# A change to a kernel

A Trainium2 kernel in raw Bass. Each change is traced through the code before it is run; then its result is given, and at the end why.

## The inputs

From the reference program:

~~~python
kernel_name = 'mk_adj_preln_d2_adj_r2_9d2d4d'
~~~

The reference program's inputs, by name, type and shape:

~~~text
x: float32 [8192, 128]
adj: float32 [8192, 8192]
L0_gnn_W: float32 [128, 128]
L0_gnn_b: float32 [128]
L1_gnn_w_par: float32 [256]
L1_gnn_b_par: float32 [1]
L1_gnn_w_chi: float32 [256]
L1_gnn_b_chi: float32 [1]
~~~

## The kernel

This version passes the check below. Parts that the changes do not touch are left out, as marked.

~~~python
import concourse.bass as bass
from concourse import mybir
from contextlib import ExitStack
F32 = mybir.dt.float32
F32R = mybir.dt.float32r
U32 = mybir.dt.uint32
ALU = mybir.AluOpType
ACT = mybir.ActivationFunctionType
AX = mybir.AxisListType.X
P = 128
KT = 4
B = P * KT
LN_EPS = 1e-5
ARTANH_MAX = 1.0 - 1e-7
MIN_NORM_SQ = 1e-30
MAX_NORM = 1.0 - 1e-5
SERIES_SQ = 0.0625
RSQRT_SEED = 0x5F3759DF
class Segment:
    def __init__(self, G, n, items, blocks, a_use, turned):
        self.G, self.n, self.items, self.blocks = G, n, items, blocks
        self.prods = [i for i in items if i[3]]
        self.nprod = len(self.prods)
        self.a_use, self.turned = dict(a_use), dict(turned)
def last_of(n, o):
    return min(o, n - 1)
class Panel:
    def __init__(self, phase, G, index):
        self.phase, self.G, self.index = phase, G, index
        self.segments = []
def plan_panels(NB):
    PASS_ORDER = {1: list(range(NB)), 2: [0, 1] + list(range(NB - 1, 1, -1))}
    panels = []
    blocks = index = slot = 0
    a_use = dict.fromkeys(range(4), 0)
    turned = dict.fromkeys(range(4), 0)
    for phase in (1, 2):
        for G in PASS_ORDER[phase]:
            pan = Panel(phase, G, index)
            if phase == 1:
                mixed = min(G, NB - G) // 2
                only_sums = (NB - G - 2 * mixed) // 4
                s0, m0 = NB - 4 * only_sums, G
                todo = [(only_sums, [(s0 + i, 4, False) for i in range(4)]),
                        (mixed, [(0, 2, True), (m0, 2, False), (1, 2, True), (m0 + 1, 2, False)])]
                quads, rest = divmod(G - 2 * mixed, 4)
                todo.append((quads, [(2 * mixed + i, 4, True) for i in range(4)]))
                if rest:
                    todo.append((1, [(G - rest + i, 0, True) for i in range(rest)]
                                 + [(m0 + 2 * mixed + i, 0, False) for i in range(4 - rest)]))
            else:
                quads, rest = divmod(NB - G, 4)
                todo = [(1, [(G + i, 0, True) for i in range(rest)])] if rest else []
                todo.append((min(quads, 1), [(G + rest + i, 0, True) for i in range(4)]))
                todo.append((quads - 1, [(G + rest + 4 + i, 4, True) for i in range(4)]))
            for n, what in todo:
                if n < 1:
                    continue
                items = [((slot + i) % 4, *w) for i, w in enumerate(what)]
                seg = Segment(G, n, items, blocks, a_use, turned)
                pan.segments.append(seg)
                slot += len(items)
                blocks += n * seg.nprod
                for b, _, _, multiplied in items:
                    a_use[b] += n
                    turned[b] += n * multiplied
            pan.multiplies = any(g.nprod for g in pan.segments)
            pan.blocks_end = blocks
            index += pan.multiplies
            panels.append(pan)
    return panels, turned
def gnn_kernel(nc, x, adj, W0, b0, w_par, b_par, w_chi, b_chi, out, x1_dram, t_dram):
    N, D = x.shape
    NB = N // B
    NT = N // P
    assert D == P and NB == 16
    adj_v = adj.rearrange("(g m p) (h c) -> g h p m c", m=KT, p=P, c=B)
    x_v = x.rearrange("(g m p) d -> g p m d", m=KT, p=P)
# ... lines 79 to 81 left out
    panels, turned_all = plan_panels(NB)
    pass1 = [p for p in panels if p.phase == 1]
    pass2 = [p for p in panels if p.phase == 2]
    pairs = [p.G // 2 * 2 for p in pass2[::2]]
    ctx = ExitStack()
    with ctx:
        def sb(name, shape, dt=F32):
            return ctx.enter_context(nc.sbuf_tensor(name, shape, dt))
        def sem(name):
            return ctx.enter_context(nc.semaphore(name))
# ... lines 92 to 94 left out
        ablk = sb("ablk", [P, 4, KT, B])
# ... lines 96 to 106 left out
        WT = sb("WT", [P, P])
# ... lines 108 to 127 left out
        T = ctx.enter_context(nc.psum_tensor("T", [P, 3, 2, B], F32))
        acc = [ctx.enter_context(nc.psum_tensor(f"acc{i}", [P, B], F32)) for i in range(2)]
        TQ = [T[:, k // 2, k % 2, :] for k in range(KT)]
        U = T[:, 2, 0, :]
        V = T[:, 2, 1, :]
# ... lines 133 to 195 left out
        PAIRS = NB // 2
        def each_run(eng, seg, body):
            if seg.n > 1:
                with eng.Fori(0, seg.n) as j:
                    body(j)
            else:
                body(0)
        def positions(G):
            for i in range(NB // 2):
                yield i, (i + 1) % (NB // 2), i % 2, G * (NB // 4) + i // 2, G * 30 + 4 * i
        UNITS_G = 30
        TAIL_UNIT = UNITS_G * NB
        TAIL_USE = NB * (NB // 4)
        @block.sync
        def _(sp):
            def load_x(g):
                sp.dma_start(x_buf[:, g % 2, :].rearrange("p (m d) -> p m d", m=KT), x_v[g]).then_inc(x_loaded[g % 2], 16)
            load_x(0)
            for pan in pass1:
                G = pan.G
                for seg in pan.segments:
                    def run(j):
                        for b, H0, step, multiplied in seg.items:
                            sp.wait_ge(rowsummed_dve[b], seg.a_use[b] + 1 + j)
                            sp.sem_inc(sp_turns, 1)
                            sp.wait_ge(rowsummed_act[b], 2 * seg.a_use[b] + 1 + 2 * j)
                            sp.sem_inc(sp_turns, 1)
                            sp.wait_ge(transposed[b], seg.turned[b] + 1 + (j if multiplied else 0))
                            sp.dma_start(ablk[:, b, :, :], adj_v[G, H0 + step * j]).then_inc(a_loaded[b], 16)
                    each_run(sp, seg, run)
                    if seg is pan.segments[0] and G + 1 < NB:
                        if G >= 1:
                            sp.wait_ge(centred, G)
                        load_x(G + 1)
            for q, pan in enumerate(pass2):
                G = pan.G
                for n, seg in enumerate(pan.segments):
                    def run(j):
                        for b, H0, step, _ in seg.items:
                            if q == n == 0:
                                sp.wait_ge(rowsummed_dve[b], 4 * NB + 1)
                                sp.wait_ge(rowsummed_act[b], 8 * NB + 1)
                            sp.wait_ge(transposed[b], seg.turned[b] + 1 + j)
                            sp.dma_start(ablk[:, b, :, :], adj_v[G, H0 + step * j]).then_inc(a_loaded[b], 16)
                    each_run(sp, seg, run)
                if q % 2:
                    p = q // 2
                    if p:
                        sp.wait_ge(x1_stored, 16 * p)
                        sp.wait_ge(norm_start, p)
                    else:
                        sp.wait_ge(centred, NB)
                    load_x(pairs[p])
                    load_x(pairs[p] + 1)
            for s in range(4):
                sp.wait_ge(transposed[s], turned_all[s] + 1)
            def tile_of(a):
                return a.rearrange("p (m d) -> p m d", m=KT)
            def load_pair(G, H, slot, last_unit):
                sp.wait_ge(turned, last_unit + 6)
                sp.wait_ge(chi_done, last_unit + 6)
                if H is None:
                    sp.dma_start(ablk[:, 2 * slot + 1, :, :], adj_v[G, G]).then_inc(pair_loaded[slot], 32)
                    sp.wait_ge(unit_used, last_unit + 6)
                    sp.dma_start(tile_of(tg[slot][:, 0, :]), t_v[G]).then_inc(pair_t_loaded[slot], 32)
                else:
                    sp.dma_start(ablk[:, 2 * slot + 1, :, :], adj_v[H, G]).then_inc(pair_loaded[slot], 16)
                    sp.dma_start(ablk[:, 2 * slot, :, :], adj_v[G, H]).then_inc(pair_loaded[slot], 16)
# ... lines 264 to 266 left out
            with sp.Fori(0, NB) as G:
                for i, r, slot, _, unit in positions(G):
                    load_pair(G, (G + r) % NB if r else None, slot, unit - (5 if i else 3))
            for g in range(NB // 2):
                load_pair(g, g + NB // 2, g % 2, TAIL_UNIT + 4 * g - (5 if g else 3))
            sp.wait_ge(par_sig, TAIL_UNIT + 2 * NB)
            for g in range(NB):
# ... lines 274 to 279 left out
        def _(pe):
# ... lines 281 to 288 left out
            def u_parts(p):
                pe.wait_ge(z_done, 2 * p + 2)
                if p:
                    pe.wait_ge(sv_read, 7 * p)
                for g, bank in ((pairs[p], U), (pairs[p] + 1, V)):
                    for k in range(KT):
                        c = slice(k * P, (k + 1) * P)
                        mm = nc.tensor.matmul(bank[:, c], outT[:, g * B + k * P:g * B + (k + 1) * P], WT[:, :],
                                              start=True, stop=True)
                    mm.then_inc(u_done, 1)
            def turn_t(p):
                pe.wait_ge(t_ready, p + 1)
                pe.wait_ge(u_read, 2 * p + 2)
                for s, bank in ((0, U), (1, V)):
                    for k in range(KT):
                        c = slice(k * P, (k + 1) * P)
                        mm = nc.tensor.transpose(bank[:, c], t_buf[:, s, c], ident[:, :])
                    mm.then_inc(sv_ready, 1)
            def score_vectors(p, spare):
                tT = [outT[:, g * B:(g + 1) * B] for g in (pairs[p], pairs[p] + 1)]
                pe.wait_ge(sv_read, 7 * p + 2)
                pe.wait_ge(z_done, min(2 * p + 3, NB))
                nc.tensor.matmul(U[:, :], w_left_rep[:, 0, :], tT[0], start=True, stop=True).then_inc(sv_ready, 1)
                nc.tensor.matmul(V[:, :], w_left_rep[:, 0, :], tT[1], start=True, stop=True).then_inc(sv_ready, 1)
                nc.tensor.matmul(spare[:, :], w_left_rep[:, 1, :], tT[0], start=True, stop=True).then_inc(sv_ready, 1)
                pe.wait_ge(sv_read, 7 * p + 3)
                nc.tensor.matmul(U[:, :], w_left_rep[:, 1, :], tT[1], start=True, stop=True).then_inc(sv_ready, 1)
                pe.wait_ge(sv_read, 7 * p + 4)
                for s in range(2):
                    for k in range(KT):
                        c = 2 * (s * KT + k)
                        mm = nc.tensor.matmul(V[:, c:c + 2], tT[s][:, k * P:(k + 1) * P], w_right[:, :],
                                              start=True, stop=True)
                mm.then_inc(sv_ready, 1)
            def turn0(seg, j, t):
                n, k = divmod(t, KT)
                b = seg.prods[n][0]
                if k == 0:
                    pe.wait_ge(a_loaded[b], 16 * (seg.a_use[b] + 1) + 16 * j)
                pe.wait_ge(lo_done, KT * seg.blocks + t + 1 + KT * seg.nprod * j)
                for m in range(KT):
                    mm = nc.tensor.transpose(TQ[k][:, m * P:(m + 1) * P], ablk[:, b, m, k * P:(k + 1) * P], ident[:, :])
                mm.then_inc(turned_tile, 1)
            def multiply0(bank, seg, j, t, start, stop):
                n, k = divmod(t, KT)
                ys = (seg.blocks + n) % 2
# ... lines 335 to 337 left out
                c = slice(k * P, (k + 1) * P)
                mm = nc.tensor.matmul(bank[:, :], y_hi[:, ys, c], at_hi[:, k, :], start=start, stop=False)
                if k == 1:
                    mm.then_inc(transposed[seg.prods[n][0]], 1)
                nc.tensor.matmul(bank[:, :], y_hi[:, ys, c], at_lo[:, k, :], start=False, stop=False)
                nc.tensor.matmul(bank[:, :], y_lo[:, ys, c], at_hi[:, k, :], start=False, stop=stop)\
                    .then_inc(at_used, 1)
            def repetition(bank, seg, j, next_seg, next_j, start=False, stop=False, after_block=None):
                nt = KT * seg.nprod
                for t in range(nt):
                    if t + 2 < nt:
                        turn0(seg, j, t + 2)
                    elif next_seg:
                        turn0(next_seg, next_j, t + 2 - nt)
                    multiply0(bank, seg, j, t, start and t == 0, stop and t == nt - 1)
                    if after_block and t % KT == KT - 1:
                        after_block(t // KT)
            stream0 = [(pan, seg) for pan in panels for seg in pan.segments if seg.nprod]
            turn0(stream0[0][1], 0, 0)
            turn0(stream0[0][1], 0, 1)
            for n, (pan, seg) in enumerate(stream0):
                i, size = pan.index, NB - pan.G
                q = i - (NB - 1)
                bank = acc[i % 2]
                first = n == 0 or stream0[n - 1][0] is not pan
                last = n + 1 == len(stream0) or stream0[n + 1][0] is not pan
                next_seg = stream0[n + 1][1] if n + 1 < len(stream0) else None
                if first:
                    before = 0
                    if i >= 2:
                        if i - 2 < NB - 1:
                            pe.wait_ge(acc_stored, i - 1)
                        else:
                            pe.wait_ge(z_done, i - 2 - (NB - 1) + 1)
                    if pan.phase == 2 and q >= 4:
                        pe.wait_ge(sv_read, 7 * ((q - 4) // 2 + 1))
                def after_block(b):
                    if q >= 2 and q % 2 == 0 and before + b == last_of(size, 1):
                        if q == 2:
                            for s in range(4):
                                pe.wait_ge(rowsummed_act[s], 8 * NB + 1)
                        u_parts(q // 2 - 1)
                    if q >= 3 and q % 2 and before + b == last_of(size, 3):
                        turn_t((q - 3) // 2)
                first_j = 0
                if seg.n > 1:
                    if first:
                        repetition(bank, seg, 0, seg, 1, start=True)
                        first_j = 1
                    if seg.n - 1 > first_j:
                        with pe.Fori(first_j, seg.n - 1) as j:
                            repetition(bank, seg, j, seg, j + 1)
                repetition(bank, seg, seg.n - 1, next_seg, 0, start=first and seg.n == 1, stop=last,
                           after_block=after_block if pan.phase == 2 and seg.n == 1 else None)
                before += seg.nprod * seg.n
                if pan.phase == 2 and q >= 3 and q % 2 and last:
                    score_vectors((q - 3) // 2, acc[(i + 1) % 2])
            u_parts(PAIRS - 1)
            turn_t(PAIRS - 1)
            score_vectors(PAIRS - 1, acc[(i + 1) % 2])
            pe.drain().then_inc(layer0_over, 1)
            pe.wait_ge(layer0_over, 4)
            pe.sem_inc(unit_used, 5)
            outg, outh = acc[0], acc[1]
            def turn(d, slot, blk, half, unit, first_of_use=None):
                if first_of_use is not None:
                    pe.wait_ge(pair_loaded[slot], 32 * first_of_use + 32)
                pe.wait_ge(mixed, unit + 3)
                for k in range(2):
                    for m in range(KT):
                        c = (2 * half + k) * P
                        mm = nc.tensor.transpose(T[:, d % 3, k, m * P:(m + 1) * P], ablk[:, 2 * slot + blk, m, c:c + P],
                                                 ident[:, :])
                mm.then_inc(turned, 1)
            def multiply(d, slot, which, half, unit, bank, start, stop, first_of_use=None):
                if first_of_use is not None:
                    pe.wait_ge(pair_t_loaded[slot], 32 * first_of_use + 32)
                pe.wait_ge(mixed, unit + 6)
                for k in range(2):
                    c = (2 * half + k) * P
                    mm = nc.tensor.matmul(bank[:, :], tg[slot][:, which, c:c + P], mix[:, d % 2, k, :],
                                          start=start and k == 0, stop=stop and k == 1)
                mm.then_inc(unit_used, 1)
            def units_of(d, slot, use, unit0, diagonal):
                if diagonal:
                    for half in range(2):
                        yield d + half, slot, 1, half, use if half == 0 else None, 0, outg, unit0 + half
                else:
                    for v in range(4):
                        o_is_g = v >= 2
                        yield (d + v, slot, 0 if o_is_g else 1, v % 2, use if v == 0 else None,
                               1 if o_is_g else 0, outg if o_is_g else outh, unit0 + v)
            def stream(units, nxt, starts, stops, before):
                for n, (d, slot, blk, half, fu, which, bank, unit) in enumerate(units):
                    if n + 2 < len(units):
                        d2, s2, blk2, half2, fu2, _, _, unit2 = units[n + 2]
                        turn(d2, s2, blk2, half2, unit2, fu2)
                    elif nxt:
                        nxt(n + 2 - len(units))
                    before(n)
                    multiply(d, slot, which, half, unit, bank, starts(n), stops(n), fu)
            turn(0, 0, 1, 0, 0, 0)
            turn(1, 0, 1, 1, 1)
            with pe.Fori(0, NB) as G:
                units = [u for i, r, slot, use, unit0 in positions(G) for u in units_of(4 * i, slot, use, unit0, r == 0)]
                def before(n):
                    if n == 2:
                        pe.wait_ge(outg_added, G + 1)
                    elif n % 4 == 0 and n < 28:
                        pe.wait_ge(outh_added, 7 * G + n // 4 + 1)
                stream(units, lambda v: turn(v, 0, 1, v, UNITS_G * G + UNITS_G + v,
                                             (NB // 4) * G + NB // 4 if v == 0 else None),
                       lambda n: n == 2 or (n % 4 == 0 and n < 28),
                       lambda n: n == UNITS_G - 1 or (n % 4 == 1 and n < 28), before)
            tail = [u for g in range(NB // 2)
                    for u in units_of(4 * g, g % 2, TAIL_USE + g // 2, TAIL_UNIT + 4 * g, False)]
            def before_tail(n):
                g, v = divmod(n, 4)
                if v == 0:
                    pe.wait_ge(outh_added, 7 * NB + g + 1)
                if v == 2:
                    pe.wait_ge(outg_added, NB + g + 1)
# ... lines 460 to 470 left out
        def _(act):
            act.dma_start(W_sb[:, :], W0).then_inc(const_loaded, 16)
            act.dma_start(b_bc[:, :], b0.partition_broadcast(P)).then_inc(const_loaded, 16)
            for c, (w, bb) in enumerate(((w_par, b_par), (w_chi, b_chi))):
                w2 = w.rearrange("(a p o) -> a p o", a=2, o=1)
                act.dma_start(w_left[:, c:c + 1], w2[0]).then_inc(const_loaded, 16)
# ... lines 477 to 484 left out
            def logarithms(p):
                act.wait_ge(ln_in, p + 1)
                nc.scalar.activation(small[:, 21, :], small[:, 20, :], ACT.Ln, bias=1.0, scale=1.0)
                nc.scalar.activation(small[:, 22, :], small[:, 20, :], ACT.Ln, bias=1.0, scale=-1.0).then_inc(ln_out, 1)
            def tT_copies(p):
                for s, bank in ((0, U), (1, V)):
                    act.wait_ge(sv_ready, 7 * p + s + 1)
                    g = pairs[p] + s
                    nc.scalar.copy(outT[:, g * B:(g + 1) * B], bank).then_inc(sv_read, 1)
            def score_copies(p, spare):
                a, b = (slice(g * B, (g + 1) * B) for g in (pairs[p], pairs[p] + 1))
                for n, (to, bank) in enumerate(((left_par_bc[:, a], U), (left_par_bc[:, b], V),
                                                (left_chi_bc[:, a], spare[:, :]), (left_chi_bc[:, b], U))):
                    act.wait_ge(sv_ready, 7 * p + 3 + n)
                    nc.scalar.copy(to, bank).then_inc(sv_read, 1)
                act.wait_ge(sv_ready, 7 * p + 7)
                nc.scalar.copy(right[:, pairs[p] * KT:(pairs[p] + 2) * KT, :],
                               V[:, 0:4 * KT].rearrange("p (k c) -> p k c", c=2)).then_inc(sv_read, 1)
            def acc_copy(pan):
                act.wait_ge(at_used, KT * pan.blocks_end + 5)
                nc.scalar.copy(outT[:, pan.G * B:(pan.G + 1) * B], acc[pan.index % 2][:, :]).then_inc(acc_stored, 1)
            for number, pan in enumerate(panels):
                G, i = pan.G, pan.index
                q = i - (NB - 1)
                if pan.phase == 1 and G >= 2:
                    act.wait_ge(y_done, G - 1)
                before = 0
                for seg in pan.segments:
                    def run(j):
                        prod = 0
                        for n, (b, H0, step, multiplied) in enumerate(seg.items):
                            def high_part(k):
                                h = KT * (seg.blocks + prod) + k + KT * seg.nprod * j
                                act.wait_ge(turned_tile, h + 1)
                                act.wait_ge(at_used, h + 2)
                                nc.scalar.copy(at_hi[:, k, :], TQ[k]).then_inc(hi_done, 1)
                            def row_sum(m):
                                H = H0 + step * j
                                if m == 1:
                                    act.wait_ge(rowsummed_act[b], 2 * seg.a_use[b] + 2 + 2 * j)
                                    act.sem_inc(act_turns, 1)
                                nc.scalar.activation(discard[b], ablk[:, b, m, :], ACT.Copy,
                                                     accum_out=rowparts[:, pan.G % 2, m, bass.ds(H, 1)])\
                                    .then_inc(rowsummed_act[b], 1)
                            if pan.phase == 1:
                                act.wait_ge(a_loaded[b], 16 * (seg.a_use[b] + 1) + 16 * j)
                                act.sem_inc(act_turns, 1)
                            if multiplied:
                                nth = seg.blocks + prod + seg.nprod * j
                                H = H0 + step * j
                                if pan.phase == 1 or pan.G == 0:
                                    act.wait_ge(y_done, H + 1)
                                    act.sem_inc(act_turns, 1)
                                act.wait_ge(at_used, KT * nth + 1)
                                act.sem_inc(act_turns, 1)
                                nc.scalar.copy(y_hi[:, (seg.blocks + prod) % 2, :], y_sb[:, H, :]).then_inc(y_hi_done, 1)
                            for half in range(2):
                                if multiplied:
                                    high_part(2 * half)
                                if pan.phase == 1:
                                    row_sum(half)
                                if multiplied:
                                    high_part(2 * half + 1)
                            prod += multiplied
                            if pan.phase == 2 and seg.n == 1 and q >= 3 and q % 2 and before + n == last_of(NB - G, 3):
                                tT_copies((q - 3) // 2)
                    each_run(act, seg, run)
                    before += seg.n * len(seg.items)
                    if seg is pan.segments[0] and number and panels[number - 1].phase == 1 and panels[number - 1].multiplies:
                        acc_copy(panels[number - 1])
                if pan.phase == 2 and q >= 2:
                    if q % 2:
                        score_copies((q - 3) // 2, acc[(i + 1) % 2])
                    else:
                        logarithms(q // 2 - 1)
            logarithms(PAIRS - 1)
# ... lines 561 to 580 left out
            with act.Fori(0, NB) as G:
                for i, r, slot, use, unit in positions(G):
                    H = (G + r) % NB if r else G
                    d = 4 * i
                    if r:
                        for v in range(2):
                            sigmoids(d + v, H, G, v, unit + v)
                        for v in range(2):
                            sigmoids(d + 2 + v, G, H, v, unit + 2 + v)
                    else:
                        for v in range(2):
                            sigmoids(d + v, G, G, v, unit + v)
# ... lines 593 to 600 left out
                nc.scalar.copy(s_all[:, g, :], T[:, g % 4 // 2, g % 2, :]).then_inc(s_copied, 1)
            act.wait_ge(norm_in, 1)
            nc.scalar.activation(fin[:, 5, :], fin[:, 4, :], ACT.Tanh).then_inc(tanh_out, 1)
        @block.gpsimd
        def _(pool):
            pool.sem_inc(chi_done, 5)
            nc.gpsimd.memset(ident[:, :], 0.0).then_inc(zero_ready, 1)
            pool.wait_ge(zero_ready, 1)
            nc.gpsimd.affine_select(out=ident[:, :], in_=ident[:, :], compare_op=ALU.not_equal, fill=1.0, base=0,
                                    pattern=[[-1, P]], channel_multiplier=1).then_inc(const_ready, 1)
            nc.gpsimd.memset(outT[:, 0:B], 0.0).then_inc(outT_zeroed, 1)
            def centre(g):
                s = g % 2
                pool.wait_ge(mean_ready, g + 1)
                if g >= 2:
                    pool.wait_ge(y_done, g - 1)
                x3 = x_buf[:, s, :].rearrange("p (m d) -> p m d", m=KT)
                c3 = cen_buf[:, s, :].rearrange("p (m d) -> p m d", m=KT)
                nc.gpsimd.tensor_tensor(c3, x3, small[:, s, 0:KT].unsqueeze(2).to_broadcast([P, KT, P]), ALU.subtract)\
                    .then_inc(pool_step, 1)
                pool_steps[0] += 1
                pool.wait_ge(pool_step, pool_steps[0])
                nc.gpsimd.tensor_tensor(sq_buf[:, s, :], cen_buf[:, s, :], cen_buf[:, s, :], ALU.mult).then_inc(centred, 1)
            def y_parts(pan, seg):
                def run(j):
                    for n, (_, H0, step, _) in enumerate(seg.prods):
                        ys = (seg.blocks + n) % 2
                        H = H0 + step * j
                        nth = seg.blocks + n + seg.nprod * j
                        pool.wait_ge(y_hi_done, nth + 1)
                        pool.sem_inc(pool_turns, 1)
                        nc.gpsimd.tensor_tensor(y_lo[:, ys, :], y_sb[:, H, :], y_hi[:, ys, :].bitcast(F32), ALU.subtract)\
                            .then_inc(y_split, 1)
                if seg.nprod:
                    each_run(pool, seg, run)
            centre(0)
            for pan in pass1:
                G = pan.G
                for seg in pan.segments:
                    y_parts(pan, seg)
                if G + 1 < NB:
                    centre(G + 1)
            def pair_rows(v, p):
                return v[pairs[p]:pairs[p] + 2].rearrange("g p m d -> p g m d")
            def buf_rows(buf):
                return buf[:, :, :].rearrange("p g (m d) -> p g m d", m=KT)
            def store_x1(p):
                pool.wait_ge(x1_ready, p + 1)
                pool.dma_start(pair_rows(x1_v, p), buf_rows(x_buf)).then_inc(x1_stored, 16)
            def store_t(p):
                pool.wait_ge(t_ready, p + 1)
                pool.dma_start(pair_rows(t_v, p), buf_rows(t_buf)).then_inc(t_stored, 16)
            def clear(p):
                pool.wait_ge(sv_ready, 7 * p + 7)
                nc.gpsimd.memset(outT[:, pairs[p] * B:(pairs[p] + 2) * B], 0.0).then_inc(outT_zeroed, 1)
            def add_bias(p):
                for s in range(2):
                    pool.wait_ge(x_loaded[s], 16 * (NB // 2 + p + 1))
                    x3 = x_buf[:, s, :].rearrange("p (m d) -> p m d", m=KT)
                    nc.gpsimd.tensor_tensor(x3, x3, b_bc[:, :].unsqueeze(1).to_broadcast([P, KT, P]), ALU.add)\
                        .then_inc(xb_ready, 1)
            for q, pan in enumerate(pass2):
                for n, seg in enumerate(pan.segments):
                    y_parts(pan, seg)
                    if n == 0 and q >= 2 and q % 2 == 0:
                        add_bias(q // 2 - 1)
                        if q >= 4:
                            clear(q // 2 - 2)
                if q >= 2:
                    if q % 2:
                        store_t((q - 3) // 2)
                    else:
                        store_x1(q // 2 - 1)
            add_bias(PAIRS - 1)
            clear(PAIRS - 2)
            store_x1(PAIRS - 1)
            store_t(PAIRS - 1)
            clear(PAIRS - 1)
            pool.wait_ge(x1_stored, 16 * PAIRS)
            pool.wait_ge(t_stored, 16 * PAIRS)
            pool.drain().then_inc(layer0_over, 1)
            pool.wait_ge(layer0_over, 4)
            def times_adj(d, slot, blk, half, unit, use=None):
                if use is not None:
                    pool.wait_ge(pair_loaded[slot], 32 * use + 32)
                pool.wait_ge(chi_sig, unit + 1)
                i = nc.gpsimd.tensor_tensor(chi[:, d % 5, :, :], chi[:, d % 5, :, :],
                                            ablk[:, 2 * slot + blk, 2 * half:2 * half + 2, :], ALU.mult)
                i.then_inc(chi_done, 1)
            with pool.Fori(0, NB) as G:
                for i, r, slot, use, unit in positions(G):
                    if r:
                        for v in range(4):
                            times_adj(4 * i + v, slot, v // 2, v % 2, unit + v, use if v == 0 else None)
                    else:
                        for v in range(2):
                            times_adj(4 * i + v, slot, 1, v, unit + v, use if v == 0 else None)
            for g in range(NB // 2):
                for v in range(4):
                    times_adj(4 * g + v, g % 2, v // 2, v % 2, TAIL_UNIT + 4 * g + v,
                              TAIL_USE + g // 2 if v == 0 else None)
            sq4 = shared[:, 0:N].rearrange("p (g c) -> p g c", c=B)
            pool.wait_ge(outg_added, NB + NB // 2 + 1)
# ... lines 704 to 707 left out
        def _(dve):
            steps = [0]
            def step(i):
                steps[0] += 1
                i.then_inc(dve_step, 1)
                dve.wait_ge(dve_step, steps[0])
            def rsqrt_seed(r, w, a, sh):
                step(nc.vector.tensor_scalar(a[sh].bitcast(U32), w[sh].bitcast(U32), 1, None, ALU.logical_shift_right))
                step(nc.vector.tensor_scalar(r[sh].bitcast(U32), a[sh].bitcast(U32), -1.0, float(RSQRT_SEED), ALU.mult, ALU.add))
            def newton(r, w, a, sh):
                step(nc.vector.tensor_tensor(a[sh], r[sh], r[sh], ALU.mult))
                step(nc.vector.scalar_tensor_tensor(out=a[sh], in0=a[sh], scalar=-0.5, in1=w[sh], op0=ALU.mult, op1=ALU.mult))
                step(nc.vector.scalar_tensor_tensor(out=r[sh], in0=a[sh], scalar=1.5, in1=r[sh], op0=ALU.add, op1=ALU.mult))
            def rows(a):
                return a.rearrange("p (m d) -> p m d", m=KT)
            def wide(a):
                return a.unsqueeze(2).to_broadcast([P, KT, P])
            for s in range(4):
                dve.sem_inc(rowsummed_dve[s], 1)
# ... lines 727 to 734 left out
            def mean_of(g):
                s = g % 2
                dve.wait_ge(x_loaded[s], 16 * (g // 2 + 1))
                if g >= 2:
                    dve.wait_ge(centred, g - 1)
                if g:
                    dve.wait_ge(mean_ready, g)
                step(nc.vector.reduce_sum(small[:, 2, 0:KT], rows(x_buf[:, s, :]), AX))
                nc.vector.tensor_scalar(small[:, s, 0:KT], small[:, 2, 0:KT], 1.0 / D, None, ALU.mult).then_inc(mean_ready, 1)
            def low_parts(seg, n, j, half):
                for k in (2 * half, 2 * half + 1):
                    h = KT * (seg.blocks + n) + k + KT * seg.nprod * j
                    dve.wait_ge(hi_done, h + 1)
                    nc.vector.tensor_tensor(at_lo[:, k, :], TQ[k], at_hi[:, k, :].bitcast(F32), ALU.subtract)\
                        .then_inc(lo_done, 1)
# ... lines 750 to 753 left out
            def y_sums(g):
                for s in range(4):
                    dve.wait_ge(rowsummed_dve[s], 4 * (g + 1) + 1)
                    dve.wait_ge(rowsummed_act[s], 8 * (g + 1) + 1)
                step(nc.vector.reduce_sum(w1[:, hi], rowparts[:, g % 2, :, :], AX))
                dve.wait_ge(centred, g + 1)
                step(nc.vector.reduce_sum(w1[:, lo], rows(sq_buf[:, g % 2, :]), AX))
            def y_variance(g):
                step(nc.vector.tensor_scalar(filled[:, hi], w1[:, hi], 0.0, None, ALU.is_gt))
                step(nc.vector.tensor_scalar(w1[:, lo], w1[:, lo], 1.0 / D, LN_EPS, ALU.mult, ALU.add))
                step(nc.vector.tensor_scalar(w1[:, hi], w1[:, hi], MIN_NORM_SQ, None, ALU.max))
            def y_seed(g):
                rsqrt_seed(r1, w1, a1, both)
            def y_newton(g):
                newton(r1, w1, a1, both)
            def y_scale(g):
                step(nc.vector.tensor_tensor(dinv[:, g * KT:(g + 1) * KT], r1[:, hi], filled[:, hi], ALU.mult))
                step(nc.vector.tensor_tensor(a1[:, lo], r1[:, lo], dinv[:, g * KT:(g + 1) * KT], ALU.mult))
            def y_rows(g):
                nc.vector.scalar_tensor_tensor(out=rows(y_sb[:, g, :]), in0=rows(cen_buf[:, g % 2, :]), scalar=0.0,
                                               in1=wide(a1[:, lo]), op0=ALU.max, op1=ALU.mult).then_inc(y_done, 1)
            Y_STAGES = (y_sums, y_variance, y_seed, y_newton, y_newton, y_newton, y_scale, y_rows)
            mean_of(0)
            for pan in pass1:
                G = pan.G
                for seg in pan.segments:
                    def run(j, stages=()):
                        prod = 0
                        for n, (b, H0, step_H, multiplied) in enumerate(seg.items):
                            def row_sum(m):
                                H = H0 + step_H * j
                                if m == 2:
                                    dve.wait_ge(a_loaded[b], 16 * (seg.a_use[b] + 1) + 16 * j)
                                i = nc.vector.reduce_sum(rowparts[:, pan.G % 2, m, bass.ds(H, 1)], ablk[:, b, m, :], AX)
                                if m == 3:
                                    i.then_inc(rowsummed_dve[b], 1)
                            for half in range(2):
                                if multiplied:
                                    low_parts(seg, prod, j, half)
                                row_sum(2 + half)
                                if stages:
                                    stages[2 * n + half](G - 1)
                            prod += multiplied
                    if seg is pan.segments[0] and G:
                        run(0, Y_STAGES)
                        if seg.n > 1:
                            with dve.Fori(1, seg.n) as j:
                                run(j)
                    else:
                        each_run(dve, seg, run)
                if G + 1 < NB:
                    mean_of(G + 1)
            def pair(a):
                return a[:, :, :].rearrange("p s (m d) -> p (s m) d", m=KT)
            def pair_wide(a):
                return a.unsqueeze(2).to_broadcast([P, 2 * KT, P])
            sm, mean, var, w, r, a = (small[:, n, :] for n in (7, 8, 9, 10, 11, 12))
            n2, rn, norm = (small[:, n, :] for n in (13, 14, 15))
            f, x2, poly, near0 = (small[:, n, :] for n in (16, 17, 18, 19))
            al = (slice(None), slice(None))
            def add_passes(q):
                g, i = pass2[q].G, pass2[q].index
                dve.wait_ge(at_used, KT * pass2[q].blocks_end + 5)
                if g:
                    dve.wait_ge(acc_stored, g)
                else:
                    dve.wait_ge(outT_zeroed, 1)
                o = outT[:, g * B:(g + 1) * B]
                nc.vector.tensor_tensor(o, acc[i % 2][:, :], o, ALU.add).then_inc(z_done, 1)
            def scale_rows(p):
                for s, bank in ((0, U), (1, V)):
                    g = pairs[p] + s
                    dve.wait_ge(u_done, 2 * p + s + 1)
                    nc.vector.tensor_tensor(rows(hsq_buf[:, s, :]), rows(bank), wide(dinv[:, g * KT:(g + 1) * KT]), ALU.mult)\
                        .then_inc(u_read, 1)
            def add_x(p):
                dve.wait_ge(u_read, 2 * p + 2)
                dve.wait_ge(xb_ready, 2 * p + 2)
                nc.vector.tensor_tensor(x_buf[:, :, :], hsq_buf[:, :, :], x_buf[:, :, :], ALU.add).then_inc(x1_ready, 1)
            def mean_rows(p):
                dve.wait_ge(x1_ready, p + 1)
                step(nc.vector.reduce_sum(sm, pair(x_buf), AX))
                step(nc.vector.tensor_scalar(mean, sm, 1.0 / D, None, ALU.mult))
            def centre_rows(p):
                nc.vector.tensor_tensor(pair(h_buf), pair(x_buf), pair_wide(mean), ALU.subtract).then_inc(norm_start, 1)
                dve.wait_ge(norm_start, p + 1)
            def square_rows(p):
                step(nc.vector.tensor_tensor(hsq_buf[:, :, :], h_buf[:, :, :], h_buf[:, :, :], ALU.mult))
            def variance(p):
                step(nc.vector.reduce_sum(var, pair(hsq_buf), AX))
                step(nc.vector.tensor_scalar(w, var, 1.0 / D, LN_EPS, ALU.mult, ALU.add))
            def variance_seed(p):
                rsqrt_seed(r, w, a, al)
            def variance_newton(p):
                newton(r, w, a, al)
            def normalise(p):
                step(nc.vector.scalar_tensor_tensor(out=pair(h_buf), in0=pair(h_buf), scalar=0.0, in1=pair_wide(r),
                                                    op0=ALU.max, op1=ALU.mult))
            def norm_squared(p):
                step(nc.vector.reduce_sum(n2, pair(hsq_buf), AX))
                step(nc.vector.tensor_scalar(n2, n2, MIN_NORM_SQ, None, ALU.max))
            def norm_seed(p):
                rsqrt_seed(rn, n2, a, al)
            def norm_newton(p):
                newton(rn, n2, a, al)
            def norm_clipped(p):
                step(nc.vector.tensor_tensor(norm, n2, rn, ALU.mult))
                nc.vector.tensor_scalar(small[:, 20, :], norm, ARTANH_MAX, None, ALU.min).then_inc(ln_in, 1)
            ROW_STAGES = (scale_rows, add_x, mean_rows, centre_rows, square_rows, variance,
                          variance_seed, variance_newton, variance_newton, variance_newton, normalise,
                          square_rows, norm_squared, norm_seed, norm_newton, norm_newton, norm_newton, norm_clipped)
            def half_log_ratio(p):
                dve.wait_ge(ln_out, p + 1)
                step(nc.vector.tensor_tensor(f, small[:, 21, :], small[:, 22, :], ALU.subtract))
                step(nc.vector.scalar_tensor_tensor(out=f, in0=f, scalar=0.5, in1=rn, op0=ALU.mult, op1=ALU.mult))
            def series_start(p):
                step(nc.vector.tensor_scalar(near0, n2, SERIES_SQ, None, ALU.is_lt))
                step(nc.vector.tensor_scalar(x2, n2, SERIES_SQ, None, ALU.min))
                step(nc.vector.tensor_scalar(poly, x2, 1.0 / 13, None, ALU.mult))
            def series(p):
                for o in (11, 9, 7, 5, 3):
                    step(nc.vector.scalar_tensor_tensor(out=poly, in0=poly, scalar=1.0 / o, in1=x2, op0=ALU.add, op1=ALU.mult))
            def series_or_logs(p):
                step(nc.vector.scalar_tensor_tensor(out=poly, in0=poly, scalar=1.0, in1=f, op0=ALU.add, op1=ALU.subtract))
                step(nc.vector.tensor_tensor(poly, poly, near0, ALU.mult))
                step(nc.vector.tensor_tensor(f, f, poly, ALU.add))
            def tangent(p):
                if p:
                    dve.wait_ge(t_stored, 16 * p)
                    dve.wait_ge(sv_ready, 7 * (p - 1) + 2)
                else:
                    for s in range(4):
                        dve.wait_ge(rowsummed_act[s], 8 * NB + 1)
                nc.vector.tensor_tensor(pair(t_buf), pair(h_buf), pair_wide(f), ALU.mult).then_inc(t_ready, 1)
                dve.wait_ge(t_ready, p + 1)
            TANGENT_STAGES = (half_log_ratio, series_start, series, series_or_logs, tangent)
            for q, pan in enumerate(pass2):
                size = NB - pan.G
                if q == 0:
                    stages, of, halves = Y_STAGES, NB - 1, 8
                elif q == 1:
                    stages, of, halves = (), 0, 1
                elif q % 2 == 0:
                    stages, of, halves = ROW_STAGES, q // 2 - 1, 2 * size
                else:
                    stages, of, halves = TANGENT_STAGES, (q - 3) // 2, 2 * (last_of(size, 3) + 1)
                done = half_blocks = 0
                for seg in pan.segments:
                    for j in range(seg.n):
                        for b in range(seg.nprod):
                            for half in range(2):
                                low_parts(seg, b, j, half)
                                half_blocks += 1
                                if half_blocks == 2 and q:
                                    add_passes(q - 1)
                                if stages is ROW_STAGES and half_blocks < 2 * last_of(size, 1) + 2:
                                    continue
                                if done < len(stages):
                                    due = -(-(len(stages) - done) // (halves - half_blocks + 1))
                                    for stage in stages[done:done + due]:
                                        stage(of)
                                    done += due
            add_passes(NB - 1)
            for stage in ROW_STAGES + TANGENT_STAGES:
                stage(PAIRS - 1)
            dve.wait_ge(sv_read, 7 * PAIRS)
            for c in range(2):
                step(nc.vector.tensor_scalar(right[:, :, c], right[:, :, c], bias2[:, c:c + 1], None, ALU.add))
            dve.wait_ge(outT_zeroed, PAIRS + 1)
            dve.drain().then_inc(layer0_over, 1)
            dve.wait_ge(layer0_over, 4)
            def par(d, unit):
                dve.wait_ge(turned, unit + 6)
                dve.wait_ge(par_sig, unit + 1)
                nc.vector.tensor_tensor(T[:, d % 3, :, :], T[:, d % 3, :, :], sig_par[:, d % 3, :, :], ALU.mult).then_inc(par_done, 1)
            def add_chi(d, unit):
                dve.wait_ge(par_done, unit + 4)
                dve.wait_ge(chi_done, unit + 6)
                dve.wait_ge(unit_used, unit + 4)
                nc.vector.tensor_tensor(mix[:, d % 2, :, :], T[:, d % 3, :, :], chi[:, d % 5, :, :], ALU.add).then_inc(mixed, 1)
            def add_out(block_no, bank, done, used, h_before, g_before):
                dve.wait_ge(unit_used, used + 6)
                dve.wait_ge(outh_added, h_before + 1)
                dve.wait_ge(outg_added, g_before + 1)
                o = outT[:, bass.ts(block_no, B)]
                nc.vector.tensor_tensor(o, bank[:, :], o, ALU.add).then_inc(done, 1)
            outg, outh = acc[0], acc[1]
            par(0, 0)
# ... lines 942 to 944 left out
            with dve.Fori(0, NB) as G:
                unit0 = UNITS_G * G
                for d in range(2, UNITS_G + 2):
# ... lines 948 to 950 left out
                    par((d + 1) % UNITS_G, unit0 + d + 1)
                    if d % 4 == 3 and d < 28:
                        r = d // 4 + 1
                        add_out((G + r) % NB, outh, outh_added, unit0 + d - 2, 7 * G + r - 1, G)
# ... lines 955 to 985 left out
_INS = ['x', 'adj', 'L0_gnn_W', 'L0_gnn_b', 'L1_gnn_w_par', 'L1_gnn_b_par', 'L1_gnn_w_chi', 'L1_gnn_b_chi']
def kernel(**inputs):
# ... lines 988 to 993 left out
    for name in _INS:
        a = _np.ascontiguousarray(inputs[name])
        arrays[f"in_{name}"] = a
        args.append(nc.dram_tensor(f"in_{name}", a.shape, _mybir.dt.from_np(a.dtype), kind="ExternalInput").ap())
    shape = arrays["in_x"].shape
    out = nc.dram_tensor("out_dram", shape, _mybir.dt.float32, kind="ExternalOutput").ap()
    x1 = nc.dram_tensor("x1_dram", shape, _mybir.dt.float32, kind="Internal").ap()
    t = nc.dram_tensor("t_dram", shape, _mybir.dt.float32, kind="Internal").ap()
    gnn_kernel(nc, *args, out, x1, t)
    r = _run(nc, [arrays], core_ids=[0])
    return r.results[0]["out_dram"]
~~~

## The check

Each version is built for the chip and then run in the instruction-level simulator with its race detector on. The run must end, and the outputs must be finite and agree with the reference within bounds. A version can fail by a data race, a semaphore race, a deadlock, NaN or inf, wrong values, a read of memory that it has not written, or a refusal by the build. The simulator fills memory that was never written with NaN and refuses most reads of bytes that still belong to an earlier tile. The race detector takes semaphore waits and drains, with what follows from them, as order. Queue order serves between TensorE's matmuls and transposes, except in the row-tile case below; on another engine it does not order a compute instruction's write after an earlier compute instruction's read, whatever the distance. It also counts as data races, when nothing orders them, two engines on one PSUM bank and 32-partition quadrant, reads included; two matmuls from different row tiles of one tiling mode into one bank and quadrant; and two Pool instructions in which different Q7 cores both read or both write the same 16 partitions, the cores being counted from each operand's start partition. A wait on an engine's compute instruction covers its earlier compute instructions. Most reads of SBUF or PSUM bytes last written under another tensor's name are refused, padding included.

## Change 1, to the kernel above

~~~diff
--- before.py
+++ after.py
@@ -24,12 +24,14 @@
         self.a_use, self.turned = dict(a_use), dict(turned)
 def last_of(n, o):
     return min(o, n - 1)
+def u_after(n):
+    return 0 if n <= 4 else 1
 class Panel:
     def __init__(self, phase, G, index):
         self.phase, self.G, self.index = phase, G, index
         self.segments = []
 def plan_panels(NB):
-    PASS_ORDER = {1: list(range(NB)), 2: [0, 1] + list(range(NB - 1, 1, -1))}
+    PASS_ORDER = {1: list(range(NB)), 2: [14, 15, 0, 1, 12, 13, 10, 11, 8, 9, 6, 7, 4, 5, 2, 3]}
     panels = []
     blocks = index = slot = 0
     a_use = dict.fromkeys(range(4), 0)
@@ -372,13 +374,14 @@
                     if pan.phase == 2 and q >= 4:
                         pe.wait_ge(sv_read, 7 * ((q - 4) // 2 + 1))
                 def after_block(b):
-                    if q >= 2 and q % 2 == 0 and before + b == last_of(size, 1):
+                    if q >= 2 and q % 2 == 0 and before + b == u_after(size):
                         if q == 2:
                             for s in range(4):
                                 pe.wait_ge(rowsummed_act[s], 8 * NB + 1)
                         u_parts(q // 2 - 1)
                     if q >= 3 and q % 2 and before + b == last_of(size, 3):
                         turn_t((q - 3) // 2)
+                pause = last and next_seg and stream0[n + 1][0].segments[0] is not next_seg
                 first_j = 0
                 if seg.n > 1:
                     if first:
@@ -387,9 +390,12 @@
                     if seg.n - 1 > first_j:
                         with pe.Fori(first_j, seg.n - 1) as j:
                             repetition(bank, seg, j, seg, j + 1)
-                repetition(bank, seg, seg.n - 1, next_seg, 0, start=first and seg.n == 1, stop=last,
+                repetition(bank, seg, seg.n - 1, None if pause else next_seg, 0, start=first and seg.n == 1, stop=last,
                            after_block=after_block if pan.phase == 2 and seg.n == 1 else None)
                 before += seg.nprod * seg.n
+                if pause:
+                    turn0(next_seg, 0, 0)
+                    turn0(next_seg, 0, 1)
                 if pan.phase == 2 and q >= 3 and q % 2 and last:
                     score_vectors((q - 3) // 2, acc[(i + 1) % 2])
             u_parts(PAIRS - 1)
@@ -532,7 +538,7 @@
                             if multiplied:
                                 nth = seg.blocks + prod + seg.nprod * j
                                 H = H0 + step * j
-                                if pan.phase == 1 or pan.G == 0:
+                                if pan.phase == 1 or q == 0:
                                     act.wait_ge(y_done, H + 1)
                                     act.sem_inc(act_turns, 1)
                                 act.wait_ge(at_used, KT * nth + 1)
@@ -890,7 +896,7 @@
             for q, pan in enumerate(pass2):
                 size = NB - pan.G
                 if q == 0:
-                    stages, of, halves = Y_STAGES, NB - 1, 8
+                    stages, of, halves = Y_STAGES, NB - 1, 2
                 elif q == 1:
                     stages, of, halves = (), 0, 1
                 elif q % 2 == 0:
@@ -906,7 +912,7 @@
                                 half_blocks += 1
                                 if half_blocks == 2 and q:
                                     add_passes(q - 1)
-                                if stages is ROW_STAGES and half_blocks < 2 * last_of(size, 1) + 2:
+                                if stages is ROW_STAGES and half_blocks < 2 * u_after(size) + 2:
                                     continue
                                 if done < len(stages):
                                     due = -(-(len(stages) - done) // (halves - half_blocks + 1))
~~~

### Trace

1. Hunks in order.
 - `u_after(n)`: new helper, 0 for n <= 4, else 1.
 - `PASS_ORDER[2]`: from 0, 1, 15, 14, ... to 14, 15, 0, 1, 12, 13, ... It changes `pairs`, the slots `b` of `ablk` in pass 2, the `a_use`/`turned` of later pass-2 segments, and which panel is q = 0.
 - PE `after_block`: the place of `u_parts` (banks U, V).
 - PE `pause`: the two look-ahead `turn0` calls move behind the last multiply when the next panel starts with an unmultiplied segment.
 - ACT: the `y_done` wait applies at q == 0 instead of at G == 0.
 - DVE: `halves` for Y_STAGES goes from 8 to 2.
 - DVE: the ROW_STAGES threshold uses `u_after`.

2. Plan numbers. In pass 1, G = 0 has no product, so G = 1..15 take index 0..14, and pass 2 takes 15..30 with q = 0..15. `pairs` = 14, 0, 12, 10, 8, 6, 4, 2. Every pass-1 segment has four items (only sums, mixed, quads, or rest padded to four), so `slot` stays 0 mod 4 and items map to b = 0, 1, 2, 3.
 The last pass-1 panel, G = 15, has mixed = 0, only_sums = 0 and divmod(15, 4) = (3, 3). Its segments are n = 3 with four products, then n = 1 with H = 12, 13, 14 multiplied on b = 0, 1, 2 and H = 15 unmultiplied on b = 3.
 Pass 2: G = 14 has quads 0, rest 2, so one segment on b = 0, 1. G = 15 has one item, b = 2. G = 0 starts at slot 3, so its first four items are b = 3, 0, 1, 2.

3. Does y of group 15 arrive in time, now that q = 0 multiplies H = 14 and H = 15? DVE runs Y_STAGES with halves = 2. At half_blocks 1, due = ceil(8/2) = 4; at 2, due = 4. All eight stages, `y_rows` included, come right after block 0. ACT waits `y_done` >= 15 for H = 14, which was met during pass-1 panel 15, and >= 16 for H = 15. DVE's first two low parts need only block 0. `y_sums(15)` waits `centred` 16, and Pool runs `centre(15)` before the products of panel 15. No cycle. Later panels follow ACT's own wait, and Pool follows `y_hi_done`. Closed by `if pan.phase == 1 or q == 0`.

4. Accumulators. At q = 1, i = 16, PE waits `acc_stored` >= 15. ACT does `acc_copy` of panel 15 after the only segment of q = 0, whose tiles PE turns before reaching q = 1. `add_passes` for g = 14 and 15 waits `acc_stored` 14 and 15; for g = 0 it waits `outT_zeroed` >= 1. These are met.

5. `u_after`. For q = 2 (size 16) it gives 1, as `last_of` did. For q = 4 (G = 12, size 4) it gives 0: `u_parts(1)` waits `z_done` >= 4, supplied by `add_passes(3)` at half_blocks 2 of DVE. That needs only block 0's low parts and the finished bank. ROW_STAGES start at half_blocks 2, with halves 8. For G = 1, `last_of(15, 3)` = 3 falls on block 0 of the second segment (before = 3, n = 1), so `turn_t` and `tT_copies` still run.

6. `pause`: only between pass-1 panels that begin with only-sum segments. Both turns are still issued once, in the same order among turns, before the next panel's first multiply. `turn0` keeps its `a_loaded` and `lo_done` waits. Closed.

7. Reloading `ablk` across the pass boundary. SP in pass 2 has
 `if q == n == 0: sp.wait_ge(rowsummed_dve[b], 4 * NB + 1)` and `rowsummed_act[b], 8 * NB + 1`, then `transposed[b]`.
 Before the change, q = 0 was G = 0, whose first segment held four items, so all four slots got the rowsum waits. Now q = 0 holds b = 0 and 1 only. Slots 2 and 3 are first reloaded at q = 1 and q = 2, where the condition is false and only `transposed[b]` remains. Does something else order the row sums?

8. Slot 2. The wait is `transposed[2]` for pass-1 panel 15, H = 14. It is incremented by the k == 1 high product of `multiply0`. Three lines of `multiply0` are left out, so its exact waits are unseen. Likely it needs hi and lo parts only up to k = 1. DVE order for that block is `low_parts` half 0, `row_sum(2)`, `low_parts` half 1, `row_sum(3)`. Both DVE row sums read `ablk[:, 2, 2..3, :]` after lo part 1. ACT's `row_sum(1)` also follows `high_part(1)`. The load `ablk[:, 2] <- adj_v[15, 15]` has no order against them. The rowsum waits on b = 0 and 1 cover the instructions before this block only.

9. Slot 3 does not depend on the unseen lines. The last pass-1 use is H = 15, unmultiplied, so `turned[3]` counts only up to the quad segment's last repetition. `transposed[3]` is therefore satisfied before the final tile is even summed. What else stands before SP's load of G = 0, H = 0 into b = 3? The q = 0 waits (rowsums of b = 0, 1), `transposed[2]`, and `sp.wait_ge(centred, NB)` before `load_x(14)`. `centred` 16 comes from `centre(15)`, whose input is `mean_of(15)`, issued before DVE's panel 15. None covers ACT `row_sum(0)`, `row_sum(1)` or DVE `row_sum(2)`, `row_sum(3)` on b = 3, which are the last sums of pass 1.

10. Could the later loads hide it? `y_sums(15)` waits on all rowsums, but it runs on DVE in q = 0, and SP takes no signal from it before the b = 3 load: its next waits on b = 0, whose `transposed` belongs to q = 0, come after b = 3. So the DMA write is unordered with ACT and DVE reads.
 The Trainium skill's SBUF page puts DMA on ports separate from the engines', with nothing there to hold SP's load back; only waits and drains, with what follows from them, order it behind the row sums.

11. Side effect: DVE's `a_loaded[3]` wait for the last tile is unordered with the new load's increments, which is a semaphore-race shape. It shares the cause, but the write to `ablk` begins before its completion increments. Wrong sums are possible only if the timing is unlucky.

12. Forecast: the order is missing on every schedule, and the detector should report a DMA write to `ablk` slots 2 and 3 against the row-sum reads. A semaphore race is second; no deadlock was found.

Verdict before the run: it fails with a data race (chance of passing: 4 in 100).

### Result

The version failed with a data race.

~~~text
RaceCondition: Single-core race (core 0)
WRITE(ablk) without proper synchronization with prior op READ(ablk) which is DVE instruction #1306, but this WRITE is only synchronized with DVE instructions through #1305. The current op is SDMA packets on HWDGE queue of SP (qSPDynamicHW) engines 0,1,2,3,4,5,6,7,8,9,10,11,12,13,14,15 (#274 on engine 0).
Prior Instruction I-25693 : DVE TensorReduce wait:S[a_loaded2]>=1024 out=[dt.float32@rowparts_set+110:[[128, 128], [1, 1]]] in=[dt.float32@ablk_set+5120:[[8192, 128], [1, 512]]] op=AluOpType.add axis=AxisListType.X 
Current Instruction I-1773 :  SP DMACopy wait:S[transposed2]>=45 out=[dt.float32@ablk_set+4096:[[8192, 128], [512, 4], [1, 512]]] in=[dt.float32@in_adj_set+62922240:[[8192, 128], [1048576, 4], [1, 512]]] queue=qSPDynamicHW mode=Copy oob_is_err=True cce_op=AluOpType.bypass single_packet=False ant_dge_precooked=True  update:S[a_loaded2]+=16
~~~

## Trying a fix

Steps 7 and 8 found it: source offset 5120 is slot 2's `row_sum(2)`, and offset 4096 starts SP's reload behind `transposed2`>=45. Slot 3 matches step 9. Separately, `add_bias` behind a four-item segment would likely deadlock `add_x` at q = 4 and 8, so it moves forward.

~~~diff
--- before.py
+++ after.py
@@ -235,5 +235,5 @@
                     def run(j):
                         for b, H0, step, _ in seg.items:
-                            if q == n == 0:
+                            if q < 3 and n == 0:
                                 sp.wait_ge(rowsummed_dve[b], 4 * NB + 1)
                                 sp.wait_ge(rowsummed_act[b], 8 * NB + 1)
@@ -668,9 +668,9 @@
             for q, pan in enumerate(pass2):
                 for n, seg in enumerate(pan.segments):
-                    y_parts(pan, seg)
                     if n == 0 and q >= 2 and q % 2 == 0:
                         add_bias(q // 2 - 1)
-                        if q >= 4:
-                            clear(q // 2 - 2)
+                    y_parts(pan, seg)
+                    if n == 0 and q >= 4 and q % 2 == 0:
+                        clear(q // 2 - 2)
                 if q >= 2:
                     if q % 2:
~~~

First reloads use slots 0 and 1 at q = 0, slot 2 at q = 1 and slot 3 at q = 2, so each now waits for its final row sums; repeated waits are already met. At q = 4, `add_x` runs at half-block 2; with the old order its bias needed block 3's high part, hence block 1's low parts. Early `add_bias` needs only x loads issued after panel q - 1. Left-out aliases remain the risk. Chance of passing: 82 in 100.

The patched version passed the check.

The pass shows that both edits together satisfy the check; the patched version was not run on a chip. The row-sum waits cure the race. No run tested the row-sum waits without the Pool edit, so the deadlock stays unproven, and its count rests on left-out lines such as the seed of `at_used`. With the Pool edit, Pool now waits for the x loads before the first `y_parts` of every panel with an even q from 2 on.

## Why change 1 failed

By the check and the message, a DMA write needs a semaphore path from an earlier read of the same bytes by another engine than the one that issues it. Before the change G = 0 came first with four items, so the guard reached every slot; now G = 14 came first with two, and slots 2 and 3 were left with `transposed` alone. A second rule, likely at stake: a stage must not wait for work that needs its own engine's later steps, as `add_x` would through `xb_ready`. A chip could sum `adj_v[15, 15]` in place of `adj_v[15, 14]` (not run).

The trace in hindsight. The forecast was right, by the real cause; steps 7 and 8 decided it, though step 8 leaned on left-out lines of `multiply0`. The failing run settles slot 2 only. Slot 3 (step 9) and the semaphore race of step 11 were not shown by a run; the row-sum waits of the patched version order both. Step 3's "come right after block 0" is inexact: the first four stages run between the two halves of block 0, the last four after it, which makes no cycle there. Step 12's "no deadlock was found" missed a likely one: at q = 4 (G = 12, size 4) due = ceil(18/7) = 3 brings `add_x` to half_blocks 2, where it waits for `xb_ready` 4, while Pool ran `add_bias` only after four y parts. That takes the seed of `at_used` as the 5 that `acc_copy` implies, and no run showed it.

To carry over. When a panel order changes, list the first use of each buffer slot after the boundary and check that a guard tied to the first panel still reaches it. Also recount which stage now waits, through another engine, on a later block of its own engine.
